# A change to a kernel

A Trainium2 kernel in raw Bass. Each change is traced through the code before it is run; then its result is given, and at the end why.

## The inputs

The reference program's inputs, by name, type and shape:

~~~text
x: float32 [4, 1024, 256]
ctx_1024: float32 [4, 77, 256]
mask_Bx1xSxS2_if1: int32 [4, 1, 1024, 77]
L0_attn_Wq: float32 [256, 256]
L0_attn_Wk: float32 [256, 256]
L0_attn_Wv: float32 [256, 256]
L0_attn_Wf1: float32 [256, 16]
L0_attn_Wf2: float32 [16, 256]
L0_attn_Wg: float32 [256, 16]
L0_attn_Wo1: float32 [256, 16]
L0_attn_Wo2: float32 [16, 256]
L0_attn_ln_w: float32 [256]
L0_attn_Wout: float32 [256, 256]
L0_xattn_Wq: float32 [256, 256]
L0_xattn_Wk: float32 [256, 256]
L0_xattn_Wv: float32 [256, 256]
L0_xattn_Wo: float32 [256, 256]
L0_xattn_bo: float32 [256]
L0_ffn_centroids: float32 [8, 256]
L0_ffn_routing_bias: float32 [8]
L0_ffn_Wfc_r: float32 [8, 1024, 256]
L0_ffn_Wproj_r: float32 [8, 256, 1024]
L0_ffn_Wfc_sh: float32 [2, 1024, 256]
L0_ffn_Wproj_sh: float32 [2, 256, 1024]
~~~

## The kernel

This version passes the check below. Parts that the changes do not touch are left out, as marked.

~~~python
from contextlib import ExitStack
import concourse.bass as bass
from concourse import mybir
F32 = mybir.dt.float32
I32 = mybir.dt.int32
ALU = mybir.AluOpType
ACT = mybir.ActivationFunctionType
AX = mybir.AxisListType
B, N, D = 4, 1024, 256
H, HD = 16, 16
SK = 77
NSH, NR, F = 2, 8, 1024
NE = NSH + NR
P = 128
KC = D // P
FG = F // P
W = B * P
TILES = N // P
QH = 4
HV, HC = 8, 4
CH = 2
NV = 2 * CH
NCH = 32
SB = CH * NCH
NSB = N // SB
R = P // SB
Q = P // NCH
O_FIRST = (3 * N - N) // 3
KEEP = O_FIRST // SB
FIRST_BOUND = O_FIRST // P
RING = 4
EH = HD + NV
QK = 2
MAX_PASSES = W // P
LN_EPS = 1e-5
NORM_EPS = 1e-12
# ... lines 37 to 43 stand in the diff
LAY_KEPT = LAY + 2 * CH
KC_SLOTS = W_COL, K_COL, V_COL, E_COL, XK_COL = range(5)
EXPERTS = range(NE)
LATE = NE - 5
STEP = 8
ROUTE = 25
def decoder_layer(nc, x, xT, ctxT, mask, wkv, wqr, wf1, wf2, wg, wo1, wo2, ln_w, wout,
                  cqT, ckT, cvT, coT, cbo, centT, rbias, wfcT, wpT, out):
    with ExitStack() as ctx:
        def sb(name, shape, dt=F32):
            return ctx.enter_context(nc.sbuf_tensor(name, shape, dt))
        def sem(name):
# ... lines 56 to 68 stand in the diff
        low_rank = sb("low_rank", [4 * HD + 1, D])
        w_f2, w_o2, c_bo = low_rank[0:HD], low_rank[2 * HD:3 * HD], low_rank[4 * HD:4 * HD + 1]
# ... lines 71 to 98 left out
        o_rows = sb("o_rows", [P, B, D])
        rt = sb("rt", [P, B, 2 * NR])
# ... lines 101 to 113 stand in the diff
        fc = sb("fc", [P, 2, KC, F])
# ... lines 115 to 125 stand in the diff
        xf1T = sb("xf1T", [HD, P])
        graw = sb("graw", [P, H])
# ... lines 128 to 144 left out
        SE = sb("SE", [P, RING, HV, EH])
        oprod = sb("oprod", [P, 2, CH, HV, EH])
# ... lines 147 to 171 stand in the diff
        LN_GATE, LN_1, LN_2, LN_3 = range(4)
        xT_v = xT.rearrange("b (c p) t -> p c b t", p=P)
# ... lines 174 to 193 left out
        def _(sp):
# ... lines 195 to 224 left out
            def period(p, m=None, f=None, load=None, bound=False, stored=None, ahead=R, stores=(None,) * R):
                def xt(j):
                    if j < ahead:
                        load_xt(p * R + (j + 2))
                def used(tile, i):
                    if tile is not None:
                        next_expert(tile, i)
                def outputs(j):
                    if stores[j] is not None:
                        store_o(stores[j])
                xt(0)
                used(f, LATE)
                if load is not None:
                    next_tile(load)
                used(f, LATE + 1)
                if not bound:
                    xt(1)
                used(f, LATE + 2)
                outputs(0)
                used(f, LATE + 3)
                used(f, LATE + 4)
                used(m, 0)
                if bound:
                    xt(1)
                used(m, 1)
                used(m, 2)
                if f is not None:
                    store_tile(f)
                used(m, 3)
                if bound:
                    if stored is not None:
                        store_tile(stored)
                    for e in EXPERTS[4:8]:
                        used(m, e)
                outputs(1)
                if not bound:
                    used(m, 4)
                elif m < TILES - 1:
                    used(m, 8)
                    used(m, 9)
# ... lines 265 to 272 left out
            sp.dma_start(hT[:, 2].rearrange("p (c n) -> p c n", c=KC), chunked(ckT)).then_inc(ctx_in, 16)
            sp.dma_start(hT[:, 3].rearrange("p (c n) -> p c n", c=KC), chunked(cvT)).then_inc(ctx_in, 16)
            load_xt(1)
            load_tile(0)
            for dst, src in ((c_q[:, :, :], cqT), (c_o[:, :, :], coT), (cent[:, :, 0], centT), (cent[:, :, 1], centT), (w_o1[:, :, :], wo1), (w_out[:, :, :], wout)):
                sp.dma_start(dst, chunked(src)).then_inc(xattn_w_in, 16)
            sp.dma_start(w_o2, wo2).then_inc(xattn_w_in, 16)
            sp.dma_start(c_bo, row(cbo)).then_inc(xattn_w_in, 16)
            sp.dma_start(r_bias[:, 1], row(rbias)).then_inc(xattn_w_in, 16)
# ... lines 282 to 289 stand in the diff
            period(6, 5, load=6, bound=True, stores=(12, 13))
            period(7, 6, load=7, bound=True, stored=5, ahead=0, stores=(14, 15))
            period(8, 7, bound=True, stored=6, ahead=0)
            store_tile(7)
            sp.wait_ge(out_stored, 16 * TILES + 1)
        @block.tensor
        def _(pe):
            mm = nc.tensor.matmul
# ... lines 298 to 352 left out
            def scores(m):
                for b in range(B):
                    for two in range(2):
                        if b:
                            pe.wait_ge(sc_sb, m * (2 * B) + (2 * b + two - 1))
                        for half in range(2):
                            for j in range(2):
                                rows = slice(QK * HD * (2 * two + j), QK * HD * (2 * two + j + 1))
# ... lines 361 to 370 left out
            def weigh_values(m, b):
                pe.wait_ge(eT_sb, m * (4 * B) + (4 * b + 4))
                for h in range(H):
                    rows = slice(h % 8 // 2 * 2 * HD, (h % 8 // 2 + 1) * 2 * HD)
# ... lines 375 to 403 left out
            def shared(m, e, between=lambda: None):
                par = e % 2
# ... lines 406 to 423 left out
                if e == 0:
                    pe.wait_ge(acc_sb, m * 2 + 1)
# ... lines 426 to 429 left out
                    ins = down(g)
                ins.then_inc(expert_used[par], 1)
# ... lines 432 to 476 stand in the diff
                    i = mm(ps[:, ACC + b // 2, (b % 2) * D:(b % 2 + 1) * D], twice[:, :], x2f[:, b], start=False, stop=b % 2 == 1)
                i.then_inc(acc_ps, 1)
# ... lines 479 to 488 stand in the diff
                    if q < preps:
                        prepare(p * R + (q // CH + 1), q % CH)
                def banks_read(q):
                    done = p * Q + (min(q, preps - 1) + CH + 1)
                    pe.wait_ge(kv_sb, min(done, NSB * CH) if isinstance(p, int) else done)
                def start():
                    if bound:
                        pe.wait_ge(gate_sb, m - FIRST_BOUND + 1)
# ... lines 497 to 524 left out
                if m is not None:
                    router(m)
                    shared(m, 0, lambda: places(m))
                    if bound and preps == Q:
                        pe.wait_ge(rt_sb, m + 1)
# ... lines 530 to 533 left out
                if upcoming is not None and not bound:
                    banks_read(3)
                    gate_rows(upcoming - FIRST_BOUND)
# ... lines 537 to 546 stand in the diff
                prepare(0, i)
            pe.wait_ge(ctx_in, 6 * 16)
            for half in range(KC):
# ... lines 550 to 552 left out
                i.then_inc(ctx_k_ps, 1)
            for b in range(B):
# ... lines 555 to 557 left out
                i.then_inc(ctx_v_ps, 1)
            pe.wait_ge(xattn_w_in, 10 * 16)
# ... lines 560 to 566 stand in the diff
            period(6, 5, bound=True, upcoming=6)
            period(7, 6, bound=True, preps=CH, upcoming=7)
            period(8, 7, bound=True, preps=0)
        @block.scalar
        def _(act):
            fn = nc.scalar.activation
# ... lines 573 to 616 left out
            def turn_weights(m, b):
                for q in range(H // QH):
                    act.wait_ge(eT_ps, m * (4 * B) + (4 * b + q + 1))
                    fn(eT[0:SK, q * QH:(q + 1) * QH].rearrange("k h g -> k (h g)"), ps[0:SK, TURNED[q], :], ACT.Copy
                       ).then_inc(eT_sb, 1)
            def weighed(m):
                for c in range(KC):
                    act.wait_ge(attT_ps, m * 2 + (c + 1))
                    fn(xtf[:, c], ps[:, WEIGHED[c], :], ACT.Copy).then_inc(attT_sb, 1)
            def router(m):
                out_of_banks(x2T, x2T_ps, x2T_sb, m)
# ... lines 628 to 639 stand in the diff
                    fn(hT[:, g % 4], ps[:, UP + g % 2, :], ACT.Gelu).then_inc(sh_gelu, 1)
                    if g == 3:
                        between()
# ... lines 643 to 701 stand in the diff
            def period(p, m=None, f=None, bound=False, preps=Q, upcoming=None):
                def prep(q):
                    if q < preps:
                        prepare(p * R + (q // CH + 1), q % CH)
                def start():
                    prep(0)
                    prep(1)
                    if bound:
                        project_rows(m - FIRST_BOUND)
                def attend():
                    if m is not None:
                        queries(m)
                        scores(m)
                def weigh():
                    if bound and upcoming is not None:
                        gate_rows(upcoming - FIRST_BOUND)
                    if m is not None:
                        exponentials(m, 0)
                        for b in range(B):
                            if b + 1 < B:
                                exponentials(m, b + 1)
                            turn_weights(m, b)
                        weighed(m)
                    if not bound:
                        prep(2)
                        prep(3)
                last_experts(f, (start, attend, weigh, lambda: None, lambda: None))
                if m is not None:
                    router(m)
                    shared(m, 0, lambda: weights(m))
                    if bound:
                        prep(2)
                        prep(3)
                    shared(m, 1)
                if upcoming is not None and not bound:
# ... lines 737 to 748 stand in the diff
            act.wait_ge(xattn_w_in, 10 * 16)
# ... lines 750 to 756 stand in the diff
            period(6, 5, bound=True, upcoming=6)
            period(7, 6, bound=True, preps=CH, upcoming=7)
            period(8, 7, bound=True, preps=0)
        @block.gpsimd
        def _(pool):
            tt = nc.gpsimd.tensor_tensor
            def rsqrt(kind, n):
                pool.wait_ge(ln_mv[kind], n * B + B)
# ... lines 765 to 770 stand in the diff
                kept = prep_of(sb_at) == PREP_KEPT
# ... lines 772 to 821 left out
            def prepare(sb_at, i, op):
# ... lines 823 to 829 stand in the diff
                    pool.wait_ge(step_done, base + (c * STEP + 4))
# ... lines 831 to 837 stand in the diff
                    tt(terms[:, :, :, NV], SE[:, (c - 1) % RING, :, 0:HD],
# ... lines 839 to 847 stand in the diff
                        for i, op in ops[n * len(ops) // left:(n + 1) * len(ops) // left]:
                            prepare(sb_at + 1, i, op)
            consts = 0
            def const(ins):
                nonlocal consts
                consts += 1
                ins.then_inc(pool_set, 1)
            def ordered():
                pool.wait_ge(pool_set, consts)
            memset, select = nc.gpsimd.memset, nc.gpsimd.affine_select
            for dst, value in ((ident[:, :], 0.0), (twice[:, :], 0.0), (before[:, :], 1.0), (ones[:, :], 1.0), (head_mask[:, :], 1.0),
# ... lines 859 to 865 stand in the diff
            const(select(out=ident[:, :], in_=ident[:, :], compare_op=ALU.not_equal, fill=1.0, base=0, pattern=[[-1, P]],
# ... lines 867 to 876 left out
            select(out=head_mask[:, :], in_=head_mask[:, :], compare_op=ALU.is_ge, fill=0.0, base=HD - 1, pattern=[[HD, 8]],
                   channel_multiplier=-1).then_inc(pool_const, 1)
# ... lines 879 to 898 stand in the diff
            red = nc.vector.tensor_reduce
            def due(t, first, count, at_once=1):
                return [i for i in range(count) if first + i // at_once == t]
            def layer_norm(t, at, kind, n, src, dst, ready=None):
                if t == at:
                    if ready is not None:
                        dve.wait_ge(*ready)
                    for b in range(B):
                        nc.vector.bn_stats(stats[:, b], src[:, b]).then_inc(ln_stats[kind], 1)
                    dve.wait_ge(ln_stats[kind], n * B + B)
                    dve.sem_inc(ln_seen[kind], 1)
                    for b in range(B):
                        nc.vector.bn_aggr(mv[:, b], stats[:, b]).then_inc(ln_mv[kind], 1)
                if t == at + 1:
                    dve.wait_ge(ln_rstd[kind], n * 2 + 2)
                    for b in range(B):
                        nc.vector.tensor_scalar(dst[:, b], src[:, b], mv[:, b, 0:1], rstd[:, b:b + 1], ALU.subtract, ALU.mult
                                                ).then_inc(ln_out[kind], 1)
# ... lines 917 to 934 left out
            def minima(t, m, at):
# ... lines 936 to 944 left out
            def shares(t, m, b, at):
# ... lines 946 to 952 left out
            def routing(m, part):
                raw_s, biased = rt[:, :, 0:NR], rt[:, :, NR:2 * NR]
                wide = lambda i: rone[:, i].unsqueeze(2).to_broadcast([P, B, NR])
                index = index8[:, :].unsqueeze(1).to_broadcast([P, B, NR])
                first_hot, second_hot = rbuf[:, 2], rbuf[:, 6]
                ts, copy = nc.vector.tensor_scalar, nc.vector.tensor_copy
                n = ROUTE_PARTS[part]
                def then(ins):
                    nonlocal n
                    n += 1
                    ins.then_inc(route, 1)
                def after():
                    dve.wait_ge(route, m * ROUTE + n)
# ... lines 966 to 988 left out
                if part == 4:
                    after()
                    tt(chosen[:, 0:B], first_hot, second_hot, ALU.add).then_inc(picked, 1)
                    then(tt(rbuf[:, 7], first_hot, second_hot, ALU.subtract))
                    after()
                    then(tt(rbuf[:, 7], rbuf[:, 7], raw_s, ALU.mult))
# ... lines 995 to 1026 stand in the diff
                if bound:
                    n = m - FIRST_BOUND
# ... lines 1029 to 1035 left out
                add_banks(t, at["resid"], x1[:, :, :], (wo_ps, m + 1), resid)
                layer_norm(t, at[LN_2], LN_2, m, x1[:, :, :], x2[:, :, :], (resid, m * 2 + 2))
# ... lines 1038 to 1045 stand in the diff
                    wide = src.unsqueeze(3).to_broadcast([P, src.shape[1], H, 2])
                    nc.vector.transpose(dst.rearrange("p n d -> p d n"), wide).then_inc(block_laid, 1)
                def by_d(src):
                    return src.rearrange("p (h d) -> p d h", h=H)
                dve.wait_ge(prep_pool, prep_before(sb_at + 1) if isinstance(sb_at, int) else sb_at * PREP + PREP)
                if later(sb_at):
                    dve.wait_ge(decayed, sb_at * NCH)
# ... lines 1053 to 1070 left out
            def steps(sb_at, keep, after=lambda t: None):
                base = sb_at * (NCH * STEP) + 2
# ... lines 1073 to 1112 left out
            def last_outputs(sb_at):
                n = sb_at - KEEP
                outputs(sb_at, NCH - 1)
                dve.wait_ge(o_sums, n * NCH + NCH)
                dve.wait_ge(o_stored, n * (CH * B * 16) + 1)
                for i in range(CH):
                    ins = nc.vector.transpose(otm[:, i].rearrange("p h a v -> p v (h a)"), osum[:, :, i].rearrange("p n v -> p v n"))
                ins.then_inc(o_ready, 1)
            def period(p, m=None, f=None, bound=False, keep=False):
                at = BOUND_AT if bound else FREE_AT
                def after(t):
# ... lines 1124 to 1129 stand in the diff
                    kept = keep and sb_at >= KEEP
                    steps(sb_at, kept, lambda t: after(j * SB + t))
                    if not isinstance(p, int) or sb_at + 1 < NSB:
                        lay_out(sb_at + 1)
                    if kept:
                        last_outputs(sb_at)
            for h in range(2):
                nc.vector.memset(SE[:, RING - 1, h * HC:(h + 1) * HC, 0:HD], 0.0).then_inc(step_done, 1)
# ... lines 1138 to 1143 left out
            for c in range(KC):
                dve.wait_ge(ctx_k_ps, c + 1)
                tt(keys[:, c], ps[:, UP + c, 0:B * SK].rearrange("p (b k) -> p b k", b=B).unsqueeze(2).to_broadcast([P, B, QK, SK]),
                   pair_mask[:, :].unsqueeze(1).unsqueeze(3).to_broadcast([P, B, QK, SK]), ALU.mult).then_inc(ctx_done, 1)
            for b in range(B):
                dve.wait_ge(ctx_v_ps, b // 2 * 2 + 2)
                for odd in range(2):
                    nc.vector.tensor_copy(
                        vals[:, b].rearrange("k (h o) d -> k o h d", o=2)[:, odd, :, odd * HD:(odd + 1) * HD],
                        ps[0:SK, ACC + b // 2, (b % 2) * D:(b % 2 + 1) * D].rearrange("k (h o d) -> k o h d", o=2, d=HD)[:, odd]
# ... lines 1154 to 1160 stand in the diff
            period(6, 5, bound=True, keep=True)
# ... lines 1162 to 1174 stand in the diff
           L0_ffn_Wproj_sh):
# ... lines 1176 to 1192 left out
    args = [nc.dram_tensor(k, a.shape, mybir.dt.from_np(a.dtype), kind="ExternalInput").ap() for k, a in arrays.items()]
    args.append(nc.dram_tensor("out_0", (TILES, P, B, D), F32, kind="ExternalOutput").ap())
    decoder_layer(nc, *args)
    r = run(nc, [arrays], core_ids=[0])
    rows = r.results[0]["out_0"].transpose(2, 0, 1, 3).reshape(B, N, D)
    return rows[:, np.argsort(order)]
~~~

## The check

Each version is built for the chip and then run in the instruction-level simulator with its race detector on. The run must end, and the outputs must be finite and agree with the reference within bounds. A version can fail by a data race, a semaphore race, a deadlock, NaN or inf, wrong values, a read of memory that it has not written, or a refusal by the build. The simulator fills memory that was never written with NaN and refuses most reads of bytes that still belong to an earlier tile.

## Change 1, to the kernel above

~~~diff
--- before.py
+++ after.py
@@ -37,7 +37,9 @@
 QSCALE = HD ** -0.5
 MASKED = 1e9 * QSCALE
 HUGE = 3e38
-FAR = 4096.0
+MAX_ALL = 2 * W // P + NR - 1
+REGION = MAX_ALL + 2
+MOVES = 2 * B
 PREP, PREP_KEPT = 42, 58
 PREP_FROM = 5
 LAY = CH + 2 * NV + 1
@@ -56,13 +58,12 @@
             return ctx.enter_context(nc.semaphore(name))
         ident, twice = sb("ident", [P, P]), sb("twice", [P, P])
         before, ones = sb("before", [P, P]), sb("ones", [P, P])
-        slots = sb("slots", [P, W + P])
         head_mask = sb("head_mask", [P, 8])
         pair_mask = sb("pair_mask", [P, QK])
         neg_half, neg_one, ln_eps = sb("neg_half", [P, H]), sb("neg_one", [P, H]), sb("ln_eps", [P, B])
         index8 = sb("index8", [P, NR])
-        pass_at = sb("pass_at", [1, MAX_PASSES])
-        lower = sb("lower", [1, NR + 1, NR])
+        pass_at = sb("pass_at", [P, MAX_PASSES])
+        lower = sb("lower", [P, NR + 1, NR])
         w_kv = sb("w_kv", [P, KC, 2 * D])
         w_q = sb("w_q", [P, KC, D])
         w_f1 = sb("w_f1", [P, KC, HD])
@@ -101,13 +102,17 @@
         rbuf = sb("rbuf", [P, 8, B, NR])
         rone = sb("rone", [P, 8, B])
         chosen = sb("chosen", [P, B + 1, NR])
-        w_tok = sb("w_tok", [P, B, NR])
-        neg_slot = sb("neg_slot", [P, B, NR])
-        over = sb("over", [1, NR, MAX_PASSES])
-        passes = sb("passes", [1, NR])
-        lterm = sb("lterm", [1, NR + 1, NR])
-        first_pass = sb("first_pass", [1, NR + 1])
+        w_tok = sb("w_tok", [P, 2, 2, B])
+        place = sb("place", [P, 2, B, NR])
+        over = sb("over", [P, NR, MAX_PASSES])
+        passes = sb("passes", [P, NR])
+        lterm = sb("lterm", [P, NR + 1, NR])
+        first_pass = sb("first_pass", [P, NR + 1])
+        first_row = sb("first_row", [P, NR])
+        row_of = sb("row_of", [P, 2, B])
+        rows = sb("rows", [P, 2, 2, B], I32)
         pass_base = sb("pass_base", [1, 1])
+        edges = sb("edges", [1, NR + 1])
         bounds = sb("bounds", [1, NR + 1], I32)
         x2f = sb("x2f", [P, B, D])
         x2T = xtf
@@ -115,11 +120,10 @@
         pj = sb("pj", [P, 2, FG, D])
         hT = sb("hT", [P, FG // 2, W])
         hR = hT[:, 0:2].rearrange("p a (g n) -> p (a g) n", n=P)
-        sel = sb("sel", [P, 2, B, P])
-        sel_w = sb("sel_w", [P, B, P])
-        selT = sb("selT", [P, B, P])
+        xg_rows = sb("xg_rows", [P, D])
         xg = sb("xg", [P, KC, P])
-        y = xg[:, :, :].rearrange("p c n -> p (c n)")
+        y = sb("y", [P, D])
+        y_back = sb("y_back", [P, 2, B, D])
         y_out = sb("y_out", [P, B, D])
         tiny = sb("tiny", [1, 1])
         xtp = sb("xtp", [P, KC, B, SB])
@@ -147,25 +151,29 @@
         osum = sb("osum", [P, NCH, CH, HV])
         otm = sb("otm", [P, CH, H, 2, HV])
         ps = ctx.enter_context(nc.psum_tensor("ps", [P, 8, 512], F32))
+        in_rows = [nc.dram_tensor(f"in_rows{i}", (REGION * P, D), F32, kind="Internal").ap() for i in range(2)]
+        out_rows = [nc.dram_tensor(f"out_rows{i}", (REGION * P, D), F32, kind="Internal").ap() for i in range(2)]
         ACC, UP, GATHER, A0, A1, PRE = 0, 2, 4, 5, 6, 7
         TURNED = UP, UP + 1, A0, A1
         WEIGHED = GATHER, PRE
         (attn_w_in, xattn_w_in, ctx_in, xt_in, expert_in0, expert_in1, tile_in, mask_in, o_stored, out_stored,
          pool_set, pool_const, dve_const, ctx_k_ps, ctx_v_ps, ctx_done, prep_a_ps, prep_b_ps, xf1_sb, fq_sb,
-         kv_sb, sum_seen, prep_pool, block_laid, block_seen, v_placed, step_done, decayed, o_terms, o_sums, o_ready,
-         cap_half, cap_done, x1T_ps, x1T_sb, q_ps, q_sb, sc_ps, sc_sb, capped, min_done, exp_done, eT_ps, eT_sb,
-         rden_done, shares_done, attT_ps, attT_sb, wo_ps, resid, x2T_ps, x2f_sb, x2T_sb, rt_ps, rt_sb, route,
-         w_done, picked, pos_ps, bounds_done, bounds_seen_pe, bounds_seen_act, gx_ps, gx_sb, xo1_ps, xo1_sb, gate_ps,
-         gate_sb, gated, wout_scaled, gT_ps, gT_sb, wout_ps, x_plus, sh_ps, sh_gelu, expert_used0, expert_used1, acc_ps,
-         acc_sb, warm, far_first, far_next, sel_first, sel_next, selw_done, gather_ps, xg_sb, up_ps, gelu_done, selT_ps, selT_sb, y_ps, y_sb) = map(sem, """
-            attn_w_in xattn_w_in ctx_in xt_in expert_in0 expert_in1 tile_in mask_in o_stored out_stored pool_set
-            pool_const dve_const ctx_k_ps ctx_v_ps ctx_done prep_a_ps prep_b_ps xf1_sb fq_sb kv_sb sum_seen
-            prep_pool block_laid block_seen v_placed step_done decayed o_terms o_sums o_ready cap_half cap_done x1T_ps
-            x1T_sb q_ps q_sb sc_ps sc_sb capped min_done exp_done eT_ps eT_sb rden_done shares_done attT_ps
-            attT_sb wo_ps resid x2T_ps x2f_sb x2T_sb rt_ps rt_sb route w_done picked pos_ps bounds_done bounds_seen_pe
-            bounds_seen_act gx_ps gx_sb xo1_ps xo1_sb gate_ps gate_sb gated wout_scaled gT_ps gT_sb wout_ps x_plus sh_ps
-            sh_gelu expert_used0 expert_used1 acc_ps acc_sb warm far_first far_next sel_first sel_next selw_done gather_ps xg_sb up_ps
-            gelu_done selT_ps selT_sb y_ps y_sb""".split())
+         kv_sb, sum_seen, prep_pool, block_laid, v_placed, step_done, decayed, o_terms, o_sums, o_ready,
+         cap_half, cap_done, x1T_ps, x1T_sb, q_ps, q_sb, sc_ps, sc_sb, capped, min_done, exp_done, eT_ps,
+         eT_sb, rden_done, shares_done, attT_ps, attT_sb, wo_ps, resid, x2T_ps, x2f_sb, x2T_sb, rt_ps, rt_sb,
+         route, w_done, picked, pos_ps, bounds_done, bounds_seen_pe, bounds_seen_act, gx_ps, gx_sb, xo1_ps,
+         xo1_sb, gate_ps, gate_sb, gated, wout_scaled, gT_ps, gT_sb, wout_ps, x_plus, sh_ps, sh_gelu,
+         expert_used0, expert_used1, acc_ps, acc_sb, warm, rows_done, scattered, xg_in, turn_ps, xg_sb, up_ps,
+         gelu_done, y_ps, y_sb, y_stored, y_complete, gathered, combined, rows_zeroed) = map(sem, """
+            attn_w_in xattn_w_in ctx_in xt_in expert_in0 expert_in1 tile_in mask_in o_stored out_stored
+            pool_set pool_const dve_const ctx_k_ps ctx_v_ps ctx_done prep_a_ps prep_b_ps xf1_sb fq_sb kv_sb
+            sum_seen prep_pool block_laid v_placed step_done decayed o_terms o_sums o_ready cap_half
+            cap_done x1T_ps x1T_sb q_ps q_sb sc_ps sc_sb capped min_done exp_done eT_ps eT_sb rden_done
+            shares_done attT_ps attT_sb wo_ps resid x2T_ps x2f_sb x2T_sb rt_ps rt_sb route w_done picked
+            pos_ps bounds_done bounds_seen_pe bounds_seen_act gx_ps gx_sb xo1_ps xo1_sb gate_ps gate_sb
+            gated wout_scaled gT_ps gT_sb wout_ps x_plus sh_ps sh_gelu expert_used0 expert_used1 acc_ps
+            acc_sb warm rows_done scattered xg_in turn_ps xg_sb up_ps gelu_done y_ps y_sb y_stored
+            y_complete gathered combined rows_zeroed""".split())
         expert_in, expert_used = (expert_in0, expert_in1), (expert_used0, expert_used1)
         ln_stats, ln_seen, ln_mv, ln_rstd, ln_out = ([sem(f"{what}{kind}") for kind in range(4)] for what in
                                                      ("stats", "stats_seen", "mv", "rstd", "norm"))
@@ -282,8 +290,12 @@
             sp.dma_start(lnw[:, :], ln_w.rearrange("(c p) -> p c", p=P), allow_slow_non_contiguous=True).then_inc(xattn_w_in, 16)
             load_expert(0)
             load_expert(1)
+            sp.wait_ge(pool_const, 1)
+            for dst in (*in_rows, *out_rows):
+                sp.dma_start(dst.rearrange("(p r) d -> p r d", p=P), o_rows[:, 0:1].to_broadcast([P, REGION, D])
+                             ).then_inc(rows_zeroed, 16)
             period(0, 0, load=1)
-            with sp.Fori(1, FIRST_BOUND - 1) as p:
+            for p in range(1, FIRST_BOUND - 1):
                 period(p, p, p - 1, load=p + 1)
             period(4, 4, 3, load=5)
             period(5, None, 4, stores=(10, 11))
@@ -432,45 +444,41 @@
             def load_bounds(m, experts):
                 pe.wait_ge(bounds_done, m + 1)
                 pe.sem_inc(bounds_seen_pe, 1)
-                edges = [pe.value_load(bounds[0:1, e - NSH:e - NSH + 1], min_val=0, max_val=TILES * NR * MAX_PASSES)
+                edges = [pe.value_load(bounds[0:1, e - NSH:e - NSH + 1], min_val=0, max_val=TILES * MAX_ALL)
                          for e in (*experts, experts[-1] + 1)]
                 return dict(zip(experts, zip(edges, edges[1:])))
+            def turn_rows():
+                for c in range(KC):
+                    i = nc.tensor.transpose(ps[:, UP, c * P:(c + 1) * P], xg_rows[:, c * P:(c + 1) * P], ident[:, :])
+                i.then_inc(turn_ps, 1)
+            def first_rows(m, lo):
+                pe.wait_ge(xg_in, (lo + (2 * m + 1)) * 16)
+                turn_rows()
             def routed(m, e, lo, hi):
                 par = e % 2
                 pe.wait_ge(expert_in[par], m * (16 * NE) + 32 * (e // 2 + 1))
-                pe.wait_ge(sel_first, m * NR + (e - NSH + 1))
                 with pe.If(lo < hi), pe.Fori(lo, hi) as n:
-                    pe.wait_ge(sel_next, n + 1)
-                    for c in range(KC):
-                        for b in range(B):
-                            i = mm(ps[:, GATHER, c * P:(c + 1) * P], x2f[:, b, c * P:(c + 1) * P], sel[:, par, b],
-                                   start=b == 0, stop=b == B - 1)
-                    i.then_inc(gather_ps, 1)
-                    pe.wait_ge(selw_done, n * B + B)
-                    for b in range(B):
-                        i = nc.tensor.transpose(ps[:, PRE, b * P:(b + 1) * P], sel_w[:, b], ident[:, :])
-                    i.then_inc(selT_ps, 1)
-                    pe.wait_ge(xg_sb, n + 1)
+                    pe.wait_ge(xg_sb, n + (m + 1))
                     for g in range(FG):
+                        if g == FG // 2:
+                            pe.wait_ge(y_sb, n + 1)
                         for c in range(KC):
                             i = mm(ps[:, UP + g // 4, g % 4 * P:(g % 4 + 1) * P], fc[:, par, c, g * P:(g + 1) * P], xg[:, c],
                                    start=c == 0, stop=c == KC - 1)
                         if g % 4 == 3:
                             i.then_inc(up_ps, 1)
-                    for c in range(KC):
-                        for g in range(FG):
-                            if c == 0 and g % 4 == 0:
-                                pe.wait_ge(gelu_done, n * 2 + (g // 4 + 1))
-                            i = mm(ps[:, UP + c, 0:P], hR[:, g], pj[:, par, g, c * P:(c + 1) * P],
-                                   start=g == 0, stop=g == FG - 1)
-                        i.then_inc(y_ps, 1)
-                    pe.wait_ge(selT_sb, n + 1)
-                    for c in range(KC):
-                        pe.wait_ge(y_sb, n * KC + (c + 1))
-                        for b in range(B):
-                            at = (b % 2) * D + c * P
-                            mm(ps[:, ACC + b // 2, at:at + P], selT[:, b], y[:, c * P:(c + 1) * P], start=False, stop=False)
+                    pe.wait_ge(gelu_done, n * 2 + 1)
+                    pe.wait_ge(xg_in, (n + (2 * m + 2)) * 16)
+                    turn_rows()
+                    pe.wait_ge(gelu_done, n * 2 + 2)
+                    for g in range(FG):
+                        i = mm(ps[:, UP + 1, 0:D], hR[:, g], pj[:, par, g], start=g == 0, stop=g == FG - 1)
+                    i.then_inc(y_ps, 1)
+                pe.wait_ge(y_ps, hi + 1)
                 pe.sem_inc(expert_used[par], 1)
+            def drained(m, hi):
+                pe.wait_ge(xg_sb, hi + (m + 1))
+                pe.wait_ge(y_sb, hi + 1)
             def residual(m):
                 pe.wait_ge(x2f_sb, m + 1)
                 for b in range(B):
@@ -479,10 +487,13 @@
             def last_experts(f, between):
                 bounds_of = load_bounds(f, EXPERTS[LATE:]) if f is not None else {}
                 for e, part in zip(EXPERTS[LATE:], between):
+                    if f is not None and e > LATE:
+                        drained(f, bounds_of[e][0])
                     part()
                     if f is not None:
                         routed(f, e, *bounds_of[e])
                 if f is not None:
+                    drained(f, bounds_of[NE - 1][1])
                     residual(f)
             def period(p, m=None, f=None, bound=False, preps=Q, upcoming=None):
                 def prep(q):
@@ -537,10 +548,13 @@
                 if m is not None:
                     own = EXPERTS[NSH:] if bound else EXPERTS[NSH:LATE]
                     bounds_of = load_bounds(m, own)
+                    first_rows(m, bounds_of[NSH][0])
                     for e in own:
                         routed(m, e, *bounds_of[e])
                 if bound:
+                    drained(m, bounds_of[NE - 1][1])
                     residual(m)
+            pe.sem_inc(y_ps, 1)
             pe.wait_ge(pool_const, 1)
             pe.wait_ge(attn_w_in, 5 * 16)
             for i in range(CH):
@@ -560,7 +574,7 @@
             pe.wait_ge(ctx_done, KC + 2 * B)
             period(0, 0)
             pe.wait_ge(wout_scaled, KC)
-            with pe.Fori(1, FIRST_BOUND - 1) as p:
+            for p in range(1, FIRST_BOUND - 1):
                 period(p, p, p - 1)
             period(4, 4, 3)
             period(5, None, 4, upcoming=5)
@@ -628,12 +642,14 @@
                 act.wait_ge(rt_ps, m + 1)
                 fn(rt[:, :, :].rearrange("g b e -> g (b e)"), ps[:, A0, 0:B * 2 * NR], ACT.Sigmoid).then_inc(rt_sb, 1)
                 act.wait_ge(ln_out[LN_2], m * B + B)
+                if m:
+                    act.wait_ge(scattered, m * (MOVES * 16))
                 fn(x2f[:, :, :].rearrange("g b d -> g (b d)"), x2[:, :, :].rearrange("g b d -> g (b d)"), ACT.Copy
                    ).then_inc(x2f_sb, 1)
             def weights(m):
                 act.wait_ge(route, m * ROUTE + 14)
-                fn(rone[:, 5], rone[:, 4], ACT.Sigmoid).then_inc(w_done, 1)
-                fn(rone[:, 6], rone[:, 4], ACT.Sigmoid, scale=-1.0).then_inc(w_done, 1)
+                fn(w_tok[:, m % 2, 0], rone[:, 4], ACT.Sigmoid).then_inc(w_done, 1)
+                fn(w_tok[:, m % 2, 1], rone[:, 4], ACT.Sigmoid, scale=-1.0).then_inc(w_done, 1)
             def shared(m, e, between=lambda: None):
                 for g in range(FG):
                     act.wait_ge(sh_ps, m * (2 * FG) + (e * FG + g + 1))
@@ -643,59 +659,54 @@
             def load_bounds(m, experts):
                 act.wait_ge(bounds_done, m + 1)
                 act.sem_inc(bounds_seen_act, 1)
-                edges = [act.value_load(bounds[0:1, e - NSH:e - NSH + 1], min_val=0, max_val=TILES * NR * MAX_PASSES)
-                         for e in (*experts, experts[-1] + 1)]
-                return dict(zip(experts, zip(edges, edges[1:])))
-            def select(e, at, far, far_count, done):
-                for b in range(B):
-                    fn(sel[:, e % 2, b], slots[:, at], ACT.Abs, bias=neg_slot[:, b, e - NSH:e - NSH + 1]).then_inc(far, 1)
-                act.wait_ge(far, far_count)
-                fn(sel[:, e % 2], sel[:, e % 2], ACT.Relu, scale=-1.0, bias=1.0).then_inc(done, 1)
-            def select_first(m, e, n):
-                count = m * NR + (e - NSH)
-                act.wait_ge(sel_first, count)
-                act.wait_ge(sel_next, n + 1)
-                select(e, slice(0, P), far_first, count * B + B, sel_first)
+                edges = [act.value_load(bounds[0:1, e - NSH:e - NSH + 1], min_val=0, max_val=TILES * MAX_ALL)
+                         for e in (NSH, *experts, experts[-1] + 1)]
+                return edges[0], dict(zip(experts, zip(edges[1:], edges[2:])))
+            def load_rows(m, at):
+                act.dma_start(xg_rows[:, :], in_rows[m % 2][bass.ds(at * P, P)]).then_inc(xg_in, 16)
+            def rows_turned(m, n):
+                act.wait_ge(turn_ps, n)
+                fn(xg[:, :, :].rearrange("p c n -> p (c n)"), ps[:, UP, 0:KC * P], ACT.Copy).then_inc(xg_sb, 1)
+            def first_rows(m, lo):
+                act.wait_ge(scattered, (m + 1) * (MOVES * 16))
+                act.dma_start(xg_rows[:, :], in_rows[m % 2][0:P]).then_inc(xg_in, 16)
+                rows_turned(m, lo + (m + 1))
+                act.dma_start(xg_rows[:, :], in_rows[m % 2][P:2 * P]).then_inc(xg_in, 16)
             def routed_experts(m, experts, before=()):
-                bounds_of = load_bounds(m, experts)
-                select_first(m, experts[0], bounds_of[experts[0]][0])
+                base, bounds_of = load_bounds(m, experts)
+                if experts[0] == NSH:
+                    first_rows(m, base)
                 for i, e in enumerate(experts):
-                    if e + 1 in experts:
-                        select_first(m, e + 1, bounds_of[e][0])
                     if i < len(before):
                         before[i]()
-                    routed(m, e, *bounds_of[e])
-            def routed(m, e, lo, hi):
-                r = e - NSH
-                act.wait_ge(sel_first, m * NR + (r + 1))
+                    routed(m, e, base, *bounds_of[e])
+                return bounds_of[experts[-1]][1]
+            def routed(m, e, base, lo, hi):
                 fn(tiny[:, :], tiny[:, :], ACT.Gelu).then_inc(warm, 1)
                 with act.If(lo < hi), act.Fori(lo, hi) as n:
-                    following = nc.s_assert_within(n + 1 - lo, 1, MAX_PASSES, skip_runtime_bounds_check_because=
-                                                   "a pass is counted for each 128 of the tile's 512 tokens at most")
-                    act.wait_ge(sel_next, n + 1)
-                    for b in range(B):
-                        fn(sel_w[:, b], sel[:, e % 2, b], ACT.Relu, scale=w_tok[:, b, r:r + 1]).then_inc(selw_done, 1)
-                    act.wait_ge(gather_ps, n + 1)
-                    fn(xg[:, :, :].rearrange("p c n -> p (c n)"), ps[:, GATHER, 0:KC * P], ACT.Copy).then_inc(xg_sb, 1)
-                    act.wait_ge(selT_ps, n + 1)
-                    fn(selT[:, :, :].rearrange("p b n -> p (b n)"), ps[:, PRE, :], ACT.Copy).then_inc(selT_sb, 1)
+                    at = nc.s_assert_within(n - base, 0, MAX_ALL - 1, skip_runtime_bounds_check_because=
+                                            "the tile's 1024 rows make no more passes than that")
                     for k in range(2):
                         act.wait_ge(up_ps, n * 2 + (k + 1))
                         fn(hT[:, k], ps[:, UP + k, :], ACT.Gelu
                            ).then_inc(gelu_done, 1)
-                    select(e, bass.ds(following * P, P), far_next, n * B + B, sel_next)
-                    for c in range(KC):
-                        act.wait_ge(y_ps, n * KC + (c + 1))
-                        fn(y[:, c * P:(c + 1) * P], ps[:, UP + c, 0:P], ACT.Copy).then_inc(y_sb, 1)
-            def sums(m):
+                    rows_turned(m, n + (m + 2))
+                    load_rows(m, at + 2)
+                    act.wait_ge(y_ps, n + 2)
+                    act.wait_ge(y_stored, n * 16 + 1)
+                    fn(y[:, :], ps[:, UP + 1, 0:D], ACT.Copy).then_inc(y_sb, 1)
+                    act.wait_ge(y_sb, n + 2)
+                    act.dma_start(out_rows[m % 2][bass.ds(at * P, P)], y[:, :]).then_inc(y_stored, 16)
+            def sums(m, hi):
                 act.wait_ge(acc_ps, m + 1)
                 act.wait_ge(out_stored, m * 16 + 1)
                 for a in range(2):
                     fn(halves(y_out[:, :, :])[:, a], ps[:, ACC + a, :], ACT.Copy).then_inc(acc_sb, 1)
+                act.wait_ge(y_stored, hi * 16 + 1)
+                act.sem_inc(y_complete, 1)
             def last_experts(f, between):
                 if f is not None:
-                    routed_experts(f, EXPERTS[LATE:], between)
-                    sums(f)
+                    sums(f, routed_experts(f, EXPERTS[LATE:], between))
                 else:
                     for part in between:
                         part()
@@ -737,12 +748,13 @@
                     gate_rows(upcoming - FIRST_BOUND)
                 if m is not None:
                     own = EXPERTS[NSH:] if bound else EXPERTS[NSH:LATE]
-                    routed_experts(m, own)
+                    hi = routed_experts(m, own)
                 if bound:
-                    sums(m)
+                    sums(m, hi)
             act.sem_inc(sh_gelu, 2)
             act.sem_inc(acc_sb, 1)
-            act.sem_inc(sel_next, 1)
+            act.sem_inc(y_sb, 1)
+            act.sem_inc(y_stored, 1)
             for i in range(CH):
                 prepare(0, i)
             act.wait_ge(pool_const, 1)
@@ -750,7 +762,7 @@
             for c in range(KC):
                 fn(w_out[:, c], w_out[:, c], ACT.Copy, scale=lnw[:, c:c + 1]).then_inc(wout_scaled, 1)
             period(0, 0)
-            with act.Fori(1, FIRST_BOUND - 1) as p:
+            for p in range(1, FIRST_BOUND - 1):
                 period(p, p, p - 1)
             period(4, 4, 3)
             period(5, None, 4, upcoming=5)
@@ -765,6 +777,23 @@
                 tt(rstd[:, :], mv[:, :, 1], ln_eps[:, 0:B], ALU.add).then_inc(ln_rstd[kind], 1)
                 pool.wait_ge(ln_rstd[kind], n * 2 + 1)
                 tt(rstd[:, :], rstd[:, :], neg_half[:, 0:B], ALU.pow).then_inc(ln_rstd[kind], 1)
+            def scatter(m, i):
+                k, b = divmod(i, B)
+                if i == 0:
+                    pool.wait_ge(rows_zeroed, 4 * 16)
+                    pool.wait_ge(rows_done, m + 1)
+                    pool.wait_ge(x2f_sb, m + 1)
+                nc.gpsimd.indirect_dma_start(in_rows[m % 2], bass.IndirectOffsetOnAxis(ap=rows[:, m % 2, k, b:b + 1], axis=0),
+                                             x2f[:, b], None).then_inc(scattered, 16)
+            def gather(m, i):
+                k, b = divmod(i, B)
+                if i == 0:
+                    pool.wait_ge(y_complete, m + 1)
+                    if m:
+                        pool.wait_ge(combined, m * MOVES)
+                nc.gpsimd.indirect_dma_start(y_back[:, k, b], None, out_rows[m % 2],
+                                             bass.IndirectOffsetOnAxis(ap=rows[:, m % 2, k, b:b + 1], axis=0)
+                                             ).then_inc(gathered, 16)
             heads = lambda a: a.rearrange("p c (h d) -> p c h d", h=H)
             by_head = lambda a: a.unsqueeze(3).to_broadcast([P, a.shape[1], H, HD])
             def preparations(sb_at):
@@ -823,7 +852,7 @@
                 if i:
                     pool.wait_ge(prep_pool, prep_before(sb_at) + i)
                 op().then_inc(prep_pool, 1)
-            def steps(sb_at, keep, following=True, norms=()):
+            def steps(sb_at, keep, following=True, jobs=()):
                 ops = list(enumerate(preparations(sb_at + 1))) if following else []
                 base = sb_at * (NCH * STEP) + 2
                 def output_terms(c):
@@ -831,7 +860,6 @@
                     tt(oprod[:, c % 2], SE[:, (c - 1) % RING].unsqueeze(1).to_broadcast([P, CH, HV, EH]),
                        rec_q[:, c].unsqueeze(2).to_broadcast([P, CH, HV, EH]), ALU.mult).then_inc(o_terms, 1)
                 pool.wait_ge(block_laid, laid_before(sb_at + 1))
-                pool.sem_inc(block_seen, 1)
                 for c in range(NCH):
                     at = base + c * STEP
                     pool.wait_ge(step_done, at + 2)
@@ -839,9 +867,9 @@
                        rec_g[:, c].unsqueeze(1).to_broadcast([P, HV, HD]), ALU.mult).then_inc(decayed, 1)
                     if keep:
                         output_terms(c)
-                    for t, kind, n in norms:
-                        if t // CH == c:
-                            rsqrt(kind, n)
+                    for at_t, job in jobs:
+                        if at_t // CH == c:
+                            job()
                     if c >= PREP_FROM:
                         pool.wait_ge(step_done, at + 6)
                         n, left = c - PREP_FROM, NCH - PREP_FROM
@@ -859,7 +887,7 @@
                                (lower[:, :, :], 1.0), (neg_half[:, :], -0.5), (neg_one[:, :], -1.0), (ln_eps[:, :], LN_EPS),
                                (o_rows[:, :, :], 0.0), (r_bias[:, 0], 0.0), (chosen[:, B], 0.0), (tiny[:, :], 0.0), (osum[:, :, :, :], 0.0), (coef[:, :, :, :], 0.0)):
                 const(memset(dst, value))
-            for dst, step, n, base in ((index8[:, :], 1, NR, -NR), (slots[:, :], 1, W + P, 0), (pass_at[:, :], P, MAX_PASSES, 0)):
+            for dst, step, n, base in ((index8[:, :], 1, NR, -NR), (pass_at[:, :], P, MAX_PASSES, 0)):
                 const(nc.gpsimd.iota(dst, pattern=[[step, n]], base=base, channel_multiplier=0,
                                      allow_small_or_imprecise_dtypes=True))
             ordered()
@@ -879,20 +907,39 @@
             pool.wait_ge(pool_set, consts)
             for i, op in enumerate(preparations(0)):
                 prepare(0, i, op)
-            def period(p, at, norms, keep=False):
+            def period(p, m=None, f=None, bound=False, keep=False):
+                at = BOUND_AT if bound else FREE_AT
+                jobs = []
+                if bound:
+                    jobs.append((at[LN_GATE] + 1, lambda: rsqrt(LN_GATE, m - FIRST_BOUND)))
+                if m is not None:
+                    jobs += [(at[LN_1] + 1, lambda: rsqrt(LN_1, m)), (at[LN_2] + 1, lambda: rsqrt(LN_2, m))]
+                    jobs += [(at["scatter"] + i * CH, lambda i=i: scatter(m, i)) for i in range(MOVES)]
+                if f is not None:
+                    jobs += [(at["gather"] + i * CH, lambda i=i: gather(f, i)) for i in range(MOVES)]
+                    jobs.append((at[LN_3] + 1, lambda: rsqrt(LN_3, f)))
                 for j in range(R):
                     sb_at = p * R + j
-                    steps(sb_at, keep and sb_at >= KEEP, not isinstance(p, int) or sb_at + 1 < NSB,
-                          [(at[kind] + 1 - j * SB, kind, n) for kind, n in norms if j == (at[kind] + 1) // SB])
-            period(0, FREE_AT, ((LN_1, 0), (LN_2, 0)))
-            with pool.Fori(1, FIRST_BOUND - 1) as p:
-                period(p, FREE_AT, ((LN_1, p), (LN_2, p), (LN_3, p - 1)))
-            period(4, FREE_AT, ((LN_1, 4), (LN_2, 4), (LN_3, 3)))
-            period(5, FREE_AT, ((LN_3, 4),), True)
-            period(6, BOUND_AT, ((LN_GATE, 0), (LN_1, 5), (LN_2, 5)), True)
-            period(7, BOUND_AT, ((LN_GATE, 1), (LN_1, 6), (LN_2, 6), (LN_3, 5)), True)
-            for kind, n in (LN_GATE, 2), (LN_1, 7), (LN_2, 7), (LN_3, 6), (LN_3, 7):
-                rsqrt(kind, n)
+                    steps(sb_at, keep and sb_at >= KEEP, sb_at + 1 < NSB,
+                          [(t - j * SB, job) for t, job in jobs if t // SB == j])
+            period(0, 0)
+            for p in range(1, FIRST_BOUND - 1):
+                period(p, p, p - 1)
+            period(4, 4, 3)
+            period(5, None, 4, keep=True)
+            period(6, 5, bound=True, keep=True)
+            period(7, 6, 5, bound=True, keep=True)
+            rsqrt(LN_GATE, 2)
+            rsqrt(LN_1, 7)
+            for i in range(MOVES):
+                gather(6, i)
+            rsqrt(LN_3, 6)
+            rsqrt(LN_2, 7)
+            for i in range(MOVES):
+                scatter(7, i)
+            for i in range(MOVES):
+                gather(7, i)
+            rsqrt(LN_3, 7)
         @block.vector
         def _(dve):
             tt = nc.vector.tensor_tensor
@@ -995,32 +1042,31 @@
                     after()
                     then(red(rone[:, 4], rbuf[:, 7], AX.X, ALU.add))
                 if part == 5:
-                    dve.wait_ge(picked, m + 1)
-                    then(ts(neg_slot[:, :, :], chosen[:, 0:B], FAR, -FAR, ALU.mult, ALU.add))
-                    after()
                     dve.wait_ge(pos_ps, m + 1)
-                    then(tt(neg_slot[:, :, :], neg_slot[:, :, :], ps[:, GATHER, 0:B * NR].rearrange("g (b e) -> g b e", b=B),
-                            ALU.subtract))
-                    total = ps[0:1, GATHER, B * NR:B * NR + NR].unsqueeze(2).to_broadcast([1, NR, MAX_PASSES])
-                    then(tt(over[:, :, :], total, pass_at[:, :].unsqueeze(1).to_broadcast([1, NR, MAX_PASSES]), ALU.is_gt))
+                    total = ps[:, GATHER, B * NR:B * NR + NR].unsqueeze(2).to_broadcast([P, NR, MAX_PASSES])
+                    then(tt(over[:, :, :], total, pass_at[:, :].unsqueeze(1).to_broadcast([P, NR, MAX_PASSES]), ALU.is_gt))
                     after()
                     then(red(passes[:, :], over[:, :, :], AX.X, ALU.add))
                     after()
-                    then(tt(lterm[:, :, :], lower[:, :, :], passes[:, :].unsqueeze(1).to_broadcast([1, NR + 1, NR]), ALU.mult))
+                    then(tt(lterm[:, :, :], lower[:, :, :], passes[:, :].unsqueeze(1).to_broadcast([P, NR + 1, NR]), ALU.mult))
                     after()
                     then(red(first_pass[:, :], lterm[:, :, :], AX.X, ALU.add))
                     after()
-                    then(tt(first_pass[:, :], first_pass[:, :], pass_base[:, :].to_broadcast([1, NR + 1]), ALU.add))
-                    after()
-                    then(copy(pass_base[:, :], first_pass[:, NR:NR + 1]))
+                    then(ts(first_row[:, :], first_pass[:, 0:NR], float(P), None, ALU.mult))
+                    then(tt(edges[:, :], first_pass[0:1, :], pass_base[:, :].to_broadcast([1, NR + 1]), ALU.add))
+                    after()
+                    then(tt(rbuf[:, 0], ps[:, GATHER, 0:B * NR].rearrange("g (b e) -> g b e", b=B),
+                            first_row[:, :].unsqueeze(1).to_broadcast([P, B, NR]), ALU.add))
+                    copy(bounds[:, :], edges[:, :]).then_inc(bounds_done, 1)
+                    then(copy(pass_base[:, :], edges[:, NR:NR + 1]))
                 if part == 6:
-                    dve.wait_ge(w_done, m * 2 + 2)
-                    then(tt(rbuf[:, 0], first_hot, wide(5), ALU.mult))
-                    then(tt(rbuf[:, 1], second_hot, wide(6), ALU.mult))
-                    after()
-                    then(tt(w_tok[:, :, :], rbuf[:, 0], rbuf[:, 1], ALU.add))
-                    after()
-                    copy(bounds[:, :], first_pass[:, :]).then_inc(bounds_done, 1)
+                    after()
+                    then(tt(place[:, 0], first_hot, rbuf[:, 0], ALU.mult))
+                    then(tt(place[:, 1], second_hot, rbuf[:, 0], ALU.mult))
+                    after()
+                    then(red(row_of[:, :, :], place[:, :, :, :], AX.X, ALU.add))
+                    after()
+                    copy(rows[:, m % 2], row_of[:, :, :]).then_inc(rows_done, 1)
                 assert n == ROUTE_PARTS[part + 1]
             def attention_after(t, m, bound, at):
                 caps(t, m)
@@ -1038,8 +1084,19 @@
                 for part, lag in enumerate(ROUTE_LAGS):
                     if t == at["routing"] + lag:
                         routing(m, part)
+            def combine(t, m, at):
+                if t == at:
+                    dve.wait_ge(acc_sb, m * 2 + 3)
+                    dve.wait_ge(w_done, m * 2 + 2)
+                    dve.wait_ge(gathered, (m + 1) * (MOVES * 16))
+                    for k in range(2):
+                        for b in range(B):
+                            if k:
+                                dve.wait_ge(combined, m * MOVES + b + 1)
+                            nc.vector.scalar_tensor_tensor(y_out[:, b], y_back[:, k, b], w_tok[:, m % 2, k, b:b + 1], y_out[:, b],
+                                                           ALU.mult, ALU.add).then_inc(combined, 1)
             def last_norm(t, m, at):
-                layer_norm(t, at, LN_3, m, y_out[:, :, :], y_out[:, :, :], (acc_sb, m * 2 + 3))
+                layer_norm(t, at, LN_3, m, y_out[:, :, :], y_out[:, :, :], (combined, m * MOVES + MOVES))
             def lay_out(sb_at):
                 kept = isinstance(sb_at, int) and sb_at >= KEEP
                 def across(dst, src):
@@ -1124,6 +1181,7 @@
                     if m is not None:
                         attention_after(t, m, bound, at)
                     if f is not None:
+                        combine(t, f, at["combine"])
                         last_norm(t, f, at[LN_3])
                 for j in range(R):
                     sb_at = p * R + j
@@ -1154,7 +1212,7 @@
                     ).then_inc(ctx_done, 1)
             lay_out(0)
             period(0, 0)
-            with dve.Fori(1, FIRST_BOUND - 1) as p:
+            for p in range(1, FIRST_BOUND - 1):
                 period(p, p, p - 1)
             period(4, 4, 3)
             period(5, None, 4, keep=True)
@@ -1162,13 +1220,15 @@
             period(7, 6, 5, bound=True, keep=True)
             for t in range(P):
                 attention_after(t, 7, True, BOUND_AT)
+                combine(t, 6, BOUND_AT["combine"])
                 last_norm(t, 6, BOUND_AT[LN_3])
             for t in range(2):
+                combine(t, 7, 0)
                 last_norm(t, 7, 0)
 ROUTE_PARTS = 0, 1, 5, 7, 11, 14, 22, ROUTE
 ROUTE_LAGS = 0, 0, 1, 1, 2, 16, 17
-FREE_AT = {1: 1, "minima": 33, "shares": (42, 44, 46, 49), "resid": 73, 2: 73, "routing": 84, 3: 105}
-BOUND_AT = {"gated": 3, 0: 3, "x_plus": 9, 1: 9, "minima": 17, "shares": (24, 26, 28, 31), "resid": 41, 2: 41, "routing": 52, 3: 87}
+FREE_AT = {1: 1, "minima": 33, "shares": (42, 44, 46, 49), "resid": 73, 2: 73, "routing": 84, "gather": 86, "scatter": 104, "combine": 106, 3: 107}
+BOUND_AT = {"gated": 3, 0: 3, "x_plus": 9, 1: 9, "minima": 17, "shares": (24, 26, 28, 31), "resid": 41, 2: 41, "routing": 52, "gather": 14, "scatter": 72, "combine": 34, 3: 35}
 def kernel(x, ctx_1024, mask_Bx1xSxS2_if1, L0_attn_Wq, L0_attn_Wk, L0_attn_Wv, L0_attn_Wf1, L0_attn_Wf2, L0_attn_Wg,
            L0_attn_Wo1, L0_attn_Wo2, L0_attn_ln_w, L0_attn_Wout, L0_xattn_Wq, L0_xattn_Wk, L0_xattn_Wv, L0_xattn_Wo,
            L0_xattn_bo, L0_ffn_centroids, L0_ffn_routing_bias, L0_ffn_Wfc_r, L0_ffn_Wproj_r, L0_ffn_Wfc_sh,
~~~

### Trace

1. Hunks in order.
   - Constants: `MAX_ALL` = 15, `REGION` = 17, `MOVES` = 8.
   - SBUF: `slots`, `sel`, `sel_w`, `selT`, `neg_slot` go. `place`, `first_row`, `row_of`, `rows`, `edges`, `xg_rows`, `y`, `y_back` come. `lower`, `over`, `passes` and others widen to P partitions.
   - Four DRAM buffers `in_rows`/`out_rows` and new semaphores come; `block_seen` goes.
   - SP zeroes the DRAM rows. All visible `Fori` period loops are unrolled.
   - PE: `routed` reworked on banks UP and UP+1, with `turn_rows`, `first_rows`, `drained`.
   - ACT: `w_tok` by parity, row loads, `y` stores, `y_complete`.
   - Pool: `scatter`, `gather`, job list, new tail.
   - DVE: routing parts 5 and 6, `combine`, `LN_3` source and slots in the schedules.

2. Space per partition. Removed: 2560 + 4096 + 2048 + 2048 + 128 for `neg_slot` + 64 net on `w_tok` = 10944. Added: `xg_rows` 1024, `y` 1024, `y_back` 8192, `place` 256, `first_row` 32, `row_of` 32, `rows` 64, `edges` 36 = 10660. The total shrinks.

3. Are route counts right? Part 5 runs 14 to 22: over, passes, lterm, first_pass, first_row, edges, rbuf 0, pass_base make 8. Part 6 runs 22 to 25: two products and one reduction make 3. Each dependent operation follows an `after()`. ACT's wait at 14 still covers `rone[:, 4]`.

4. Does the placement give right rows? The removed formula matched slot to the value in GATHER, so that value is a zero-based position. The new row adds `first_pass * 128`, relative to the tile. 1024 choices over 8 experts make at most 8 + 7 = 15 passes, so rows stay below 1920 of 2176. The prefetch reads block `at + 2` ≤ 16, the last of 17. The total in PSUM is now read on every partition. The `places` matmuls and the select that fills `lower` are left out, so this rests on them; `before` and `ones` are full [P, P], and `chosen[:, B]` is zero.

5. `bounds` is now written without the `w_done` wait. Can ACT still be loading tile m-1's bounds? Its last `value_load` precedes `router(m)`, which increments `rt_sb`. Routing's first part consumes the sigmoid output for that tile; that wait is in left-out lines. For PE, `pos_ps` of m comes after the last `value_load` for tile m-1. No visible opening remains.

6. Row loads, by count. For m=0, lo=0: the first load makes `xg_in` 16 and PE waits 16. `turn_ps` is 1, ACT waits 1, `xg_sb` becomes 1, and the second load makes 32. Pass 0: PE waits `xg_sb` 1, later `xg_in` 32, and turns; ACT waits `turn_ps` 2. Middle, m=3, lo=27, n=30: `turn_ps` before is 4 + 30 = 34, ACT waits 35; `xg_in` wanted is (30+8)*16, matching 30 pass loads plus 8 openings. Last pass: `drained` wants hi+m+1, which is reached.

7. Banks in one pass. UP is written for g 0..3 only after ACT copied the turned rows. UP+1 waits `y_sb >= n+1`, seeded to 1. `turn_rows` overwrites UP after `gelu_done >= 2n+1`; the y matmul overwrites UP+1 after 2n+2. `xg` is overwritten after `turn_ps`, whose transposes follow the up matmuls, and matmuls complete in program order by the Trainium skill's TensorE page. At attention parts `drained` separates PE from ACT on both banks. Clean.

8. `y` and `out_rows`. ACT waits `y_stored >= 16n+1`, seeded to 1, so store n-1 has fully landed. The DMA waits `y_sb >= n+2`. `sums` waits `16*hi+1` and then raises `y_complete`, so `gather` reads landed rows. Zeroing is ahead of both: pool waits `rows_zeroed >= 64` before scatter 0, and ACT stores only after `scattered`. SP reads `o_rows` after `pool_const`, which follows `ordered()` over the memsets.

9. Each tile makes N+2 loads but N+1 turns. Is the last prefetch into `xg_rows` ordered before tile m+1's first load? No wait on `xg_in` stands between. The `y` store of that pass is issued after the prefetch on the same ACT queue; both have 128 partitions, so all 16 engines. The Trainium skill's DMA page says the strongly ordered semaphore write lands after every earlier write from that SDMA engine. ACT waits the full `y_stored` in `sums` before the next `first_rows`. On the chip this closes; it is the thinnest link if a detector counts only direct completions.

10. Reuse by parity. `scatter(m)` follows `gather(m-1)`, which waited `y_complete >= m`. PE's first wait for m-1 covers the dangling load of m-2. ACT's stores into `out_rows[m % 2]` come after `scattered`, and `gather(m-1)` waited `combined >= 8(m-1)`, which covers gathers of m-2. `rows` and `w_tok` use two halves and DVE has combined m-2 before routing m. `x2f` is rewritten after `scattered >= 128m`. The eight scatters of a tile are unordered among themselves, but each (token, expert) has its own row.

11. Deadlock. Free period: gather at 86..100, combine at 106, scatter at 104..118 after routing ends at 101. `y_complete(f)` needs the last experts and residual, which also precede the router that DVE needs at 84. Bound period 7: gather(5) at 14 needs period 6's experts; SP hands on slots for experts 4 to 7 before `outputs(1)`. Combine at 34 follows the last gather at 28. Tail: rsqrt GATE, LN_1, gather 6, LN_3 at 35, LN_2 at 41, scatter 7, gather 7, in DVE's order. No cycle is found.

12. `combine`: `acc_sb` reaches 2m+3, `w_done` 2m+2, `gathered` 128(m+1). For k=1, `combined >= 8m+b+1` orders the read of `y_out[:, b]` after its k=0 write. LN_3 waits 8m+8. The weights match first and second choice.

13. Removed `block_seen` has only a sequencer increment in the printed lines. `indirect_dma_start` runs from the Pool queue, where the Trainium skill places indirect DMA; ACT's plain DMAs are legal.

14. No certain fault was found. The riskiest access is the unconsumed prefetch into `xg_rows`, closed by `act.wait_ge(y_stored, hi * 16 + 1)`. Next are the unordered scatters into one DRAM tensor, closed by distinct rows. A data race report is the main alternative. The forecast is a pass.

Verdict before the run: it passes the check (chance of passing: 66 in 100).

### Result

The version passed the check. It also gave the right result on a Trainium2 chip.

## Why change 1 passed

A near version failed with a semaphore race:

~~~text
SemaphoreRace: DVE (I-21401) waits for semaphore $191 gathered >= 64, which can be met by Pool (I-15587) (incremented it to 16), Pool (I-15595) (incremented it to 32), Pool (I-15605) (incremented it to 48), Pool (I-15615) (incremented it to 64) and also by Pool (I-15623) (incremented it to 80), Pool (I-15633) (incremented it to 96), Pool (I-15641) (incremented it to 112), Pool (I-15651) (incremented it to 128): on hardware the wait may pass after either.
~~~

From that version to this one:

~~~diff
--- before.py
+++ after.py
@@ -1089,6 +1089,6 @@
                     dve.wait_ge(acc_sb, m * 2 + 3)
                     dve.wait_ge(w_done, m * 2 + 2)
+                    dve.wait_ge(gathered, (m + 1) * (MOVES * 16))
                     for k in range(2):
-                        dve.wait_ge(gathered, m * (MOVES * 16) + (k + 1) * (B * 16))
                         for b in range(B):
                             if k:
~~~

The near version breaks in `combine`. `gather` issues eight indirect DMAs with no wait on `gathered` between them, and all add 16 to `gathered`. For tile 0 the near version waited for 64 at k=0, through `m * (MOVES * 16) + (k + 1) * (B * 16)`. The message says that this value "can be met by" the increments to 16, 32, 48 and 64 and also by those to 80 up to 128. The k=1 gathers could therefore help to fill the count while a `y_back[:, 0, b]` row is still landing.

The version here waits once, before the loop over `k`, for `(m + 1) * (MOVES * 16)`: 128 for tile 0, the sum of all eight DMAs. No subset reaches it. The next tile's gathers cannot contribute either. Their `pool.wait_ge(combined, m * MOVES)` needs the eight `combined` increments that DVE makes only after its own wait.

The deciding rule comes from the message, and the Trainium skill's page "DMA: Bandwidth & Descriptors" supports it: with DMAs in flight on one semaphore, engine completions of a later one can fill the count for an earlier one. The near version on a chip: not run.

The trace in hindsight. The forecast was right. Step 12 decided the case with `gathered` 128(m+1), eight DMAs of 16, but did not ask whether other increments could meet the wait. Step 10 holds the other half, `combined`, though it used it for buffer reuse. The simulator pass settles the detector doubt of step 9 about the last prefetch into `xg_rows`; for the chip, step 9's strong-order argument from the skill page remains the reason, with one correct chip run beside it. Steps 4, 5 and 13 rested partly on left-out lines: `places` and the `lower` select, the routing's first wait, and other uses of `block_seen`.

To carry over. When several DMAs are issued without waits between them and share one semaphore, check that each wait asks for the total of all of them, and that the next batch cannot be issued until that wait has passed or all the increments it counts have been made.
